# A change to a kernel

A Trainium2 kernel in raw Bass. Each change is traced through the code before it is run; then its result is given, and at the end why.

## The inputs

From the reference program:

~~~python
kernel_name = 'mk_cond_resid_d4_seqx_r8_d8b294'
~~~

The reference program's inputs, by name, type and shape:

~~~text
x: float32 [8, 128, 128]
cond_8: float32 [8, 8]
L0_cond_W_base: float32 [128, 128]
L0_cond_b_base: float32 [128]
L0_cond_As: float32 [8, 16, 128]
L0_cond_Bs: float32 [8, 128, 16]
L1_cond_weight: float32 [8, 128, 128]
L1_cond_mask: float32 [128, 128]
L1_cond_bias: float32 [128]
L2_cond_skill_gate: float32 [8, 128, 512]
L2_cond_skill_up: float32 [8, 128, 512]
L2_cond_skill_down: float32 [8, 512, 128]
L2_cond_shared_gate: float32 [128, 512]
L2_cond_shared_up: float32 [128, 512]
L2_cond_shared_down: float32 [512, 128]
L3_cond_W_up: float32 [8, 256, 128]
L3_cond_b_up: float32 [8, 256]
L3_cond_W_gate: float32 [8, 256, 128]
L3_cond_b_gate: float32 [8, 256]
L3_cond_W_down: float32 [8, 128, 256]
L3_cond_b_down: float32 [8, 128]
~~~

## The kernel

This version passes the check below.

~~~python
import concourse.bass as bass
from concourse import mybir
from contextlib import ExitStack
B, S, C = 8, 128, 128
E = 8
R = 16
I = 512
H = 256
T = I // 128
HC = H // 128
OL = E * C // 128
OH = C // OL
HALF = B // 2
N = HALF * S
TOP_K = 2
SCALING = 32.0 / R
STOP_SCALE = 1.0 / 12
NSH = 2 * T
LOWEST = -3.0e38
WARM = 8
def build(nc, x, cond, w_base, b_base, a_s, b_s, w1, mask, bias1, sk_gate, sk_up, sk_down,
          sh_gate, sh_up, sh_down, w_up, b_up, w_gate, b_gate, w_down, b_down, out):
    fp32, fp32r, i32 = mybir.dt.float32, mybir.dt.float32r, mybir.dt.int32
    ALU, ACT, AX = mybir.AluOpType, mybir.ActivationFunctionType, mybir.AxisListType
    ctx = ExitStack()
    with ctx:
        ctx.enter_context(nc.allow_non_contiguous_dma(reason="columns of biases"))
        def sb(name, shape, dt=fp32):
            return ctx.enter_context(nc.sbuf_tensor(name, shape, dt))
        def sem(name):
            return ctx.enter_context(nc.semaphore(name))
        ident = sb("ident", [128, 128])
        seg = sb("seg", [128, E])
        delta = sb("delta", [128, OH])
        rev = sb("rev", [128, E])
        condb = sb("condb", [128, B * E])
        segcond = sb("segcond", [128, B, E])
        wcol = sb("wcol", [128, B])
        wcol2 = sb("wcol2", [128, B])
        mix1 = sb("mix1", [128, B, OH])
        m1 = sb("m1", [128, B])
        m2 = sb("m2", [128, B])
        eq = sb("eq", [128, B, E])
        val = sb("val", [128, B, E])
        rank = sb("rank", [128, TOP_K, B])
        hot1 = sb("hot1", [128, B, E])
        hot2 = sb("hot2", [128, B, E])
        rest = sb("rest", [128, B, E])
        chosen = sb("chosen", [128, B * TOP_K], i32)
        shifted = sb("shifted", [128, B, E])
        expo = sb("expo", [128, B, E])
        total = sb("total", [128, B])
        rtotal = sb("rtotal", [128, B])
        prob = sb("prob", [128, B, E])
        picked = sb("picked", [128, B, E])
        pk = sb("pk", [128, B, TOP_K])
        pksum = sb("pksum", [128, B])
        rpksum = sb("rpksum", [128, B])
        wnorm = sb("wnorm", [128, B, TOP_K])
        wpart = sb("wpart", [128, B, TOP_K])
        wsel = sb("wsel", [128, B * TOP_K])
        x_in = sb("x_in", [S, B, C])
        a_sb = sb("a_sb", [128, C])
        b_sb = sb("b_sb", [C, 128])
        base_sb = sb("base_sb", [C, C])
        mask_sb = sb("mask_sb", [C, C])
        small_t = sb("small_t", [C, 2, C])
        base_t, mask_t = small_t[:, 0, :], small_t[:, 1, :]
        warm = sb("warm", [128, 128])
        b0col = sb("b0col", [C, 1])
        b1col = sb("b1col", [C, 1])
        w1_sb = sb("w1_sb", [128, OL, C])
        p1 = sb("p1", [C, B, C])
        b_mix = sb("b_mix", [128, B, C])
        p0 = sb("p0", [C, B, C])
        x_t = sb("x_t", [C, B * S])
        x1_t = sb("x1_t", [C, B * S])
        x2_t = sb("x2_t", [C, B * S])
        x2s = sb("x2s", [C, B * S])
        shg = sb("shg", [128, I])
        shu = sb("shu", [128, I])
        shd = sb("shd", [128, T, C])
        shg_h, shg_l = sb("shg_h", [128, I], fp32r), sb("shg_l", [128, I], fp32r)
        shu_h, shu_l = sb("shu_h", [128, I], fp32r), sb("shu_l", [128, I], fp32r)
        shd_h, shd_l = sb("shd_h", [128, T, C], fp32r), sb("shd_l", [128, T, C], fp32r)
        x2_h, x2_l = sb("x2_h", [C, B * S], fp32r), sb("x2_l", [C, B * S], fp32r)
        hid_h, hid_l = sb("hid_h", [128, 3, N], fp32r), sb("hid_l", [128, 3, N], fp32r)
        gate_w = sb("gate_w", [128, 2 * TOP_K, I])
        up_w = sb("up_w", [128, 2 * TOP_K, I])
        down_w = sb("down_w", [128, 2 * TOP_K, T, C])
        gelu = sb("gelu", [128, 2, N])
        hid = sb("hid", [128, 2, N])
        w3 = sb("w3", [128, 2, 3, H])
        w3_t = sb("w3_t", [128, 3, HC, 128])
        bias3 = sb("bias3", [E, 2 * H + C])
        bias_t = sb("bias_t", [128, 2 * HC + 1, E])
        bias_hot = sb("bias_hot", [128, 2 * HC + 1, B, E])
        bsel = sb("bsel", [128, 2 * HC + 1, B])
        x3_t = sb("x3_t", [C, 2, S])
        x3b_t = sb("x3b_t", [C, 2, S])
        half3 = sb("half3", [128, HC, S])
        tanh3 = sb("tanh3", [128, HC, S])
        gate3 = sb("gate3", [128, HC, S])
        hid3 = sb("hid3", [128, HC, S])
        out_sb = sb("out_sb", [S, 2, C])
        bank = [ctx.enter_context(nc.psum_tensor(f"bank{n}", [128, 512], fp32)) for n in range(8)]
        g_ps, u_ps = bank[0:2], bank[2:4]
        shg_ps = [bank[0], bank[1], bank[6]]
        shu_ps = [bank[2], bank[3], bank[4]]
        acc_ps = bank[4]
        sh_acc = [bank[5], bank[7]]
        w3a_ps, w3b_ps = bank[5], bank[6]
        out_ps = bank[6]
        ug3_ps = bank[7]
        cond_in, a_in, b_in, base_in, mask_in = sem("cond_in"), sem("a_in"), sem("b_in"), sem("base_in"), sem("mask_in")
        bias_in, bias3_in = sem("bias_in"), sem("bias3_in")
        x_loaded = [sem("x_loaded0"), sem("x_loaded1")]
        w1_in, shg_in, shu_in, shd_in = sem("w1_in"), sem("shg_in"), sem("shu_in"), sem("shd_in")
        sh_high, sh_low = sem("sh_high"), sem("sh_low")
        x2_high, x2_low, hid_high, hid_low = sem("x2_high"), sem("x2_low"), sem("hid_high"), sem("hid_low")
        pair_in = [sem(f"pair_in{n}") for n in range(2 * TOP_K)]
        w3_in = [sem(f"w3_in{n}") for n in range(2)]
        stored = [sem(f"stored{n}") for n in range(2)]
        pool_step = sem("pool_step")
        consts = sem("consts")
        dve_step = sem("dve_step")
        mix_ready, routed, shifted_ready, expo_ready = sem("mix_ready"), sem("routed"), sem("shifted_ready"), sem("expo_ready")
        warm_ready, wcol_ready = sem("warm_ready"), sem("wcol_ready")
        biast_done, biast_ready = sem("biast_done"), sem("biast_ready")
        xt_done, xt_ready = sem("xt_done"), sem("xt_ready")
        bt_done, smallt_done, smallt_ready = sem("bt_done"), sem("smallt_done"), sem("smallt_ready")
        b_mixed, p0_done, p0_ready = sem("b_mixed"), sem("p0_done"), sem("p0_ready")
        p1_done, p1_ready = sem("p1_done"), sem("p1_ready")
        x1_done, x1_ready = sem("x1_done"), sem("x1_ready")
        x2_done, x2_ready = sem("x2_done"), sem("x2_ready")
        g_done, u_done, gelu_ready, hid_ready, down_done = (
            sem("g_done"), sem("u_done"), sem("gelu_ready"), sem("hid_ready"), sem("down_done"))
        x2s_ready = sem("x2s_ready")
        w3t_done, w3t_ready = sem("w3t_done"), sem("w3t_ready")
        x3_ready, x3b_ready = sem("x3_ready"), sem("x3b_ready")
        ug3_done, half3_ready, tanh3_ready, gate3_ready, hid3_ready = (
            sem("ug3_done"), sem("half3_ready"), sem("tanh3_ready"), sem("gate3_ready"), sem("hid3_ready"))
        out_done, out_ready = sem("out_done"), sem("out_ready")
        def columns(b):
            return bass.DynSlice(b * S, S)
        def at_least(v, n):
            return not isinstance(v, int) or v >= n
        def is_last(b):
            return isinstance(b, int) and b == B - 1
        def w3b_of(b):
            return g_ps[0] if is_last(b) else w3b_ps
        def fills(b, q):
            return (b - q) // 2 + 1
        def shared_parts():
            return ((shg[:, :], shg_h[:, :], shg_l[:, :]), (shu[:, :], shu_h[:, :], shu_l[:, :]),
                    (shd[:, :, :], shd_h[:, :, :], shd_l[:, :, :]))
        block = ctx.enter_context(nc.Block())
        @block.sync
        def _(sp):
            sp.dma_start(condb[:, :], cond.rearrange("b e -> (b e)").partition_broadcast(128)).then_inc(cond_in, 16)
            for h in range(2):
                sp.dma_start(x_in[:, HALF * h:HALF * (h + 1), :],
                             x[HALF * h:HALF * (h + 1), :, :].rearrange("b s c -> s b c")).then_inc(x_loaded[h], 16)
            sp.dma_start(w1_sb[:, :, :], w1.rearrange("g (oh ol) t -> (g oh) ol t", ol=OL)).then_inc(w1_in, 16)
            sp.dma_start(shg[:, :], sh_gate).then_inc(shg_in, 16)
            sp.dma_start(shu[:, :], sh_up).then_inc(shu_in, 16)
            sp.dma_start(shd[:, :, :], sh_down.rearrange("(p t) c -> p t c", t=T)).then_inc(shd_in, 16)
            sp.wait_ge(routed, 1)
            def load_pair(b, k, q, used=None):
                slot = TOP_K * q + k
                e = sp.value_load(chosen[0:1, bass.DynSlice(TOP_K * b + k, 1)], min_val=0, max_val=E - 1)
                if used is not None:
                    sp.wait_ge(down_done, used)
                sp.dma_start(gate_w[:, slot, :],
                             sk_gate[bass.DynSlice(e, 1), :, :].rearrange("o h i -> (o h) i")).then_inc(pair_in[slot], 16)
                sp.dma_start(up_w[:, slot, :],
                             sk_up[bass.DynSlice(e, 1), :, :].rearrange("o h i -> (o h) i")).then_inc(pair_in[slot], 16)
                sp.dma_start(down_w[:, slot, :, :],
                             sk_down[bass.DynSlice(e, 1), :, :].rearrange("o (p t) c -> (o p) t c", t=T)
                             ).then_inc(pair_in[slot], 16)
            def load_w3(b, q, used=None):
                e = sp.value_load(chosen[0:1, bass.DynSlice(TOP_K * b, 1)], min_val=0, max_val=E - 1)
                if used is not None:
                    sp.wait_ge(w3t_done, used)
                for n, w in enumerate((w_up, w_gate)):
                    sp.dma_start(w3[:, q, n, :], w[bass.DynSlice(e, 1), :, :].rearrange("o (p c) d -> (o p) (c d)", c=HC)
                                 ).then_inc(w3_in[q], 16)
                sp.dma_start(w3[:, q, 2, :], w_down[bass.DynSlice(e, 1), :, :].rearrange("o d h -> (o d) h")
                             ).then_inc(w3_in[q], 16)
            def store(b, q):
                sp.wait_ge(out_ready, b + 1)
                sp.dma_start(out[bass.DynSlice(b, 1), :, :].rearrange("o s c -> (o s) c"),
                             out_sb[:, q, :]).then_inc(stored[q], 16)
            def refill(b, q, first=True, second=True, stores=True):
                if first:
                    load_pair(b + 1, 1, 1 - q, NSH + TOP_K * b)
                if stores:
                    store(b - 2, q)
                if first:
                    load_w3(b + 1, 1 - q, 2 * b)
                if second:
                    load_pair(b + 2, 0, q, NSH + TOP_K * b + 1)
            for b in range(2):
                for k in range(TOP_K):
                    load_pair(b, k, b)
                load_w3(b, b)
            refill(0, 0, first=False, stores=False)
            refill(1, 1, stores=False)
            with sp.Fori(1, 3) as j:
                for q in range(2):
                    refill(2 * j + q, q)
            refill(B - 2, 0, second=False)
            store(B - 3, 1)
            store(B - 2, 0)
            store(B - 1, 1)
            for q in range(2):
                sp.wait_ge(stored[q], 16 * (B // 2))
        @block.gpsimd
        def _(pool):
            pool.memset(ident[:, :], 0.0).then_inc(pool_step, 1)
            pool.memset(seg[:, :], 1.0).then_inc(pool_step, 1)
            pool.wait_ge(pool_step, 2)
            pool.affine_select(out=ident[:, :], in_=ident[:, :], compare_op=ALU.not_equal, fill=1.0, base=0,
                               pattern=[[-1, 128]], channel_multiplier=1).then_inc(consts, 1)
            pool.affine_select(out=seg[:, :], in_=seg[:, :], compare_op=ALU.is_ge, fill=0.0, base=0,
                               pattern=[[-R, E]], channel_multiplier=1).then_inc(pool_step, 1)
            pool.wait_ge(pool_step, 3)
            pool.affine_select(out=seg[:, :], in_=seg[:, :], compare_op=ALU.is_ge, fill=0.0, base=R - 1,
                               pattern=[[R, E]], channel_multiplier=-1).then_inc(consts, 1)
            pool.iota(rev[:, :], [[-1, E]], base=E, channel_multiplier=0,
                      allow_small_or_imprecise_dtypes=True).then_inc(consts, 1)
            pool.dma_start(mask_sb[:, :], mask).then_inc(mask_in, 16)
            pool.dma_start(b0col[:, :], b_base.rearrange("(o a) -> o a", a=1)).then_inc(bias_in, 16)
            pool.dma_start(b1col[:, :], bias1.rearrange("(o a) -> o a", a=1)).then_inc(bias_in, 16)
            pool.dma_start(bias3[:, 0:H], b_up).then_inc(bias3_in, 16)
            pool.dma_start(bias3[:, H:2 * H], b_gate).then_inc(bias3_in, 16)
            pool.dma_start(bias3[:, 2 * H:2 * H + C], b_down).then_inc(bias3_in, 16)
            for n, (w, high, low) in enumerate(shared_parts()):
                pool.wait_ge(sh_high, n + 1)
                pool.tensor_tensor(low, w, high.bitcast(fp32), ALU.subtract).then_inc(sh_low, 1)
            for k in range(NSH):
                pool.wait_ge(hid_high, k + 1)
                pool.tensor_tensor(hid_l[:, k % 3, :], hid[:, k % 2, :], hid_h[:, k % 3, :].bitcast(fp32),
                                   ALU.subtract).then_inc(hid_low, 1)
        @block.scalar
        def _(act):
            act.dma_start(b_sb[:, :].rearrange("o (e r) -> o e r", r=R), b_s.rearrange("e o r -> o e r")
                          ).then_inc(b_in, 16)
            act.dma_start(a_sb[:, :], a_s.rearrange("e r c -> (e r) c")).then_inc(a_in, 16)
            act.dma_start(base_sb[:, :], w_base).then_inc(base_in, 16)
            for h in range(2):
                act.wait_ge(xt_done, h + 1)
                act.activation(x_t[:, N * h:N * (h + 1)], bank[h][:, :], ACT.Copy).then_inc(xt_ready, 1)
            act.wait_ge(smallt_done, 1)
            act.activation(small_t[:, :, :].rearrange("p n c -> p (n c)"), bank[7][:, 0:2 * C],
                           ACT.Copy).then_inc(smallt_ready, 1)
            act.wait_ge(shifted_ready, 1)
            act.activation(expo[:, :, :], shifted[:, :, :], ACT.Exp).then_inc(expo_ready, 1)
            for (w, high, _), loaded in zip(shared_parts(), (shg_in, shu_in, shd_in)):
                act.wait_ge(loaded, 16)
                act.activation(high, w, ACT.Copy).then_inc(sh_high, 1)
            act.wait_ge(biast_done, 1)
            act.activation(bias_t[:, :, :].rearrange("p n e -> p (n e)"), bank[7][:, 0:(2 * HC + 1) * E],
                           ACT.Copy).then_inc(biast_ready, 1)
            act.preload_act_table(ACT.Gelu_apprx_tanh)
            def gelu_step(k, n, ps):
                act.wait_ge(g_done, k + 1)
                if at_least(k, 2):
                    act.wait_ge(hid_ready, k - 1)
                act.activation(gelu[:, n, :], ps[:, :], ACT.Gelu_apprx_tanh).then_inc(gelu_ready, 1)
            def copy_out(b, q):
                act.wait_ge(out_done, b + 1)
                if at_least(b, 2):
                    act.wait_ge(stored[q], 16 * (fills(b, q) - 1))
                act.activation(out_sb[:, q, :], out_ps[:, 0:C], ACT.Copy).then_inc(out_ready, 1)
            def copy_w3_up_gate(b):
                act.wait_ge(w3t_done, 2 * b + 1)
                act.activation(w3_t[:, 0:2, :, :].rearrange("p n c d -> p (n c d)"), w3a_ps[:, :],
                               ACT.Copy).then_inc(w3t_ready, 1)
            def copy_w3_down(b):
                act.wait_ge(w3t_done, 2 * b + 2)
                act.activation(w3_t[:, 2, :, :].rearrange("p c d -> p (c d)"), w3b_of(b)[:, H:2 * H],
                               ACT.Copy).then_inc(w3t_ready, 1)
            def tanh_step(b):
                act.wait_ge(half3_ready, HC * (b + 1))
                act.activation(tanh3[:, :, :], half3[:, :, :], ACT.Tanh).then_inc(tanh3_ready, 1)
            def batch(b, q, last=True, before_last=True):
                gelu_step(NSH + TOP_K * b, 0, g_ps[0])
                if before_last:
                    copy_out(b - 2, q)
                if last:
                    copy_w3_up_gate(b - 1)
                gelu_step(NSH + TOP_K * b + 1, 1, g_ps[1])
                if last:
                    copy_w3_down(b - 1)
                    tanh_step(b - 1)
            for k in range(NSH):
                gelu_step(k, k % 2, shg_ps[k % 3])
                act.wait_ge(hid_ready, k + 1)
                if k >= 3:
                    act.wait_ge(down_done, k - 2)
                act.activation(hid_h[:, k % 3, :], hid[:, k % 2, :], ACT.Copy).then_inc(hid_high, 1)
            batch(0, 0, last=False, before_last=False)
            batch(1, 1, before_last=False)
            with act.Fori(1, B // 2) as j:
                for q in range(2):
                    batch(2 * j + q, q)
            copy_w3_up_gate(B - 1)
            tanh_step(B - 1)
            copy_out(B - 2, 0)
            copy_w3_down(B - 1)
            copy_out(B - 1, 1)
        @block.vector
        def _(dve):
            steps = [0]
            def then(ins):
                steps[0] += 1
                ins.then_inc(dve_step, 1)
                dve.wait_ge(dve_step, steps[0])
            def over_e(a):
                return a.unsqueeze(2).broadcast_to([128, B, E])
            def over_b(a):
                return a.unsqueeze(1).broadcast_to([128, B, a.shape[1]])
            dve.memset(warm[:, :], 0.0).then_inc(warm_ready, 1)
            cond3 = condb[:, :].rearrange("p (b e) -> p b e", e=E)
            dve.wait_ge(cond_in, 16)
            dve.wait_ge(consts, 3)
            then(dve.tensor_tensor(segcond[:, :, :], cond3, over_b(seg[:, :]), ALU.mult))
            then(dve.reduce_sum(wcol[:, :], segcond[:, :, :], axis=AX.X))
            then(dve.tensor_scalar(wcol2[:, :], wcol[:, :], SCALING, None, ALU.mult))
            then(dve.reduce_sum(delta[:, :], ident[:, :].rearrange("p (e j) -> p j e", j=OH), axis=AX.X))
            dve.tensor_tensor(mix1[:, :, :], wcol[:, :].unsqueeze(2).broadcast_to([128, B, OH]),
                              over_b(delta[:, :]), ALU.mult).then_inc(mix_ready, 1)
            then(dve.reduce_max(m1[:, :], cond3, axis=AX.X))
            dve.tensor_tensor(shifted[:, :, :], cond3, over_e(m1[:, :]), ALU.subtract).then_inc(shifted_ready, 1)
            dve.wait_ge(bt_done, 1)
            for h in range(2):
                bs = slice(HALF * h, HALF * (h + 1))
                dve.tensor_tensor(b_mix[:, bs, :], bank[2][:, 0:C].unsqueeze(1).broadcast_to([128, HALF, C]),
                                  wcol2[:, bs].unsqueeze(2).broadcast_to([128, HALF, C]), ALU.mult).then_inc(b_mixed, 1)
            dve.wait_ge(smallt_ready, 1)
            for h in range(2):
                dve.wait_ge(p0_done, h + 1)
                dve.tensor_tensor(p0[:, HALF * h:HALF * (h + 1), :], bank[3 + h][:, :].rearrange("c (b o) -> c b o", o=C),
                                  base_t.unsqueeze(1).broadcast_to([C, HALF, C]), ALU.add).then_inc(p0_ready, 1)
            for h in range(2):
                dve.wait_ge(p1_done, h + 1)
                ols = slice(h * (OL // 2), (h + 1) * (OL // 2))
                dve.tensor_tensor(
                    p1[:, :, :].rearrange("t b (oh ol) -> t ol b oh", ol=OL)[:, ols, :, :],
                    bank[5 + h][:, :].rearrange("t (ol b oh) -> t ol b oh", b=B, oh=OH),
                    mask_t.rearrange("t (oh ol) -> t ol oh", ol=OL)[:, ols, :].unsqueeze(2)
                    .broadcast_to([128, OL // 2, B, OH]), ALU.mult).then_inc(p1_ready, 1)
            dve.wait_ge(bias_in, 32)
            for h in range(2):
                dve.wait_ge(x1_done, h + 1)
                dve.wait_ge(xt_ready, h + 1)
                dve.scalar_tensor_tensor(x1_t[:, N * h:N * (h + 1)], bank[h][:, :], b0col[:, 0:1],
                                         x_t[:, N * h:N * (h + 1)], ALU.add, ALU.add).then_inc(x1_ready, 1)
            for h in range(2):
                dve.wait_ge(x2_done, h + 1)
                dve.wait_ge(x1_ready, h + 1)
                for dst, done in ((x2_h, x2_high), (x2_t, x2_ready)):
                    dve.scalar_tensor_tensor(dst[:, N * h:N * (h + 1)], bank[3 + h][:, :], b1col[:, 0:1],
                                             x1_t[:, N * h:N * (h + 1)], ALU.add, ALU.add).then_inc(done, 1)
                dve.wait_ge(x2_ready, h + 1)
                dve.tensor_tensor(x2_l[:, N * h:N * (h + 1)], x2_t[:, N * h:N * (h + 1)],
                                  x2_h[:, N * h:N * (h + 1)].bitcast(fp32), ALU.subtract).then_inc(x2_low, 1)
            def route_first():
                then(dve.tensor_tensor(eq[:, :, :], cond3, over_e(m1[:, :]), ALU.is_equal))
                then(dve.tensor_tensor(val[:, :, :], eq[:, :, :], over_b(rev[:, :]), ALU.mult))
                then(dve.reduce_max(rank[:, 0, :], val[:, :, :], axis=AX.X))
                then(dve.tensor_tensor(hot1[:, :, :], val[:, :, :], over_e(rank[:, 0, :]), ALU.is_equal))
                then(dve.scalar_tensor_tensor(rest[:, :, :], hot1[:, :, :], LOWEST, cond3, ALU.mult, ALU.add))
            def route_second():
                then(dve.reduce_max(m2[:, :], rest[:, :, :], axis=AX.X))
                then(dve.tensor_tensor(eq[:, :, :], rest[:, :, :], over_e(m2[:, :]), ALU.is_equal))
                then(dve.tensor_tensor(val[:, :, :], eq[:, :, :], over_b(rev[:, :]), ALU.mult))
                then(dve.reduce_max(rank[:, 1, :], val[:, :, :], axis=AX.X))
                dve.tensor_scalar(chosen[:, :].rearrange("p (b k) -> p k b", k=TOP_K), rank[:, :, :], -1.0, float(E),
                                  ALU.mult, ALU.add).then_inc(routed, 1)
            def softmax():
                then(dve.tensor_tensor(hot2[:, :, :], val[:, :, :], over_e(rank[:, 1, :]), ALU.is_equal))
                dve.wait_ge(expo_ready, 1)
                then(dve.reduce_sum(total[:, :], expo[:, :, :], axis=AX.X))
                then(dve.reciprocal(rtotal[:, :], total[:, :]))
                then(dve.tensor_tensor(prob[:, :, :], expo[:, :, :], over_e(rtotal[:, :]), ALU.mult))
            def chosen_probabilities():
                for k, hot in enumerate((hot1, hot2)):
                    then(dve.tensor_tensor(picked[:, :, :], prob[:, :, :], hot[:, :, :], ALU.mult))
                    then(dve.reduce_sum(pk[:, :, k], picked[:, :, :], axis=AX.X))
            def expert_weights():
                then(dve.reduce_sum(pksum[:, :], pk[:, :, :], axis=AX.X))
                then(dve.reciprocal(rpksum[:, :], pksum[:, :]))
                then(dve.tensor_tensor(wnorm[:, :, :], pk[:, :, :],
                                       rpksum[:, :].unsqueeze(2).broadcast_to([128, B, TOP_K]), ALU.mult))
                then(dve.tensor_scalar(wpart[:, :, :], wnorm[:, :, :], 1.0 - STOP_SCALE, None, ALU.mult))
                then(dve.scalar_tensor_tensor(wsel[:, :].rearrange("p (b k) -> p b k", k=TOP_K), wnorm[:, :, :],
                                              STOP_SCALE, wpart[:, :, :], ALU.mult, ALU.add))
            def bias_columns():
                dve.wait_ge(biast_ready, 1)
                n = 2 * HC + 1
                then(dve.tensor_tensor(bias_hot[:, :, :, :], bias_t[:, :, :].unsqueeze(2).broadcast_to([128, n, B, E]),
                                       hot1[:, :, :].unsqueeze(1).broadcast_to([128, n, B, E]), ALU.mult))
                then(dve.reduce_sum(bsel[:, :, :], bias_hot[:, :, :, :], axis=AX.X))
            def hidden(k, n, weight=None):
                dve.wait_ge(gelu_ready, k + 1)
                dve.wait_ge(u_done, k + 1)
                if isinstance(k, int) and 2 <= k < NSH + 2:
                    dve.wait_ge(hid_low, k - 1)
                elif at_least(k, 2):
                    dve.wait_ge(down_done, k - 1)
                if weight is None:
                    dve.tensor_tensor(hid[:, n, :], gelu[:, n, :], shu_ps[k % 3][:, :], ALU.mult).then_inc(hid_ready, 1)
                else:
                    dve.scalar_tensor_tensor(hid[:, n, :], gelu[:, n, :], wsel[:, bass.DynSlice(weight, 1)],
                                             u_ps[n][:, :], ALU.mult, ALU.mult).then_inc(hid_ready, 1)
            def add_shared(h):
                dve.wait_ge(down_done, T * (h + 1))
                dve.tensor_tensor(x2s[:, N * h:N * (h + 1)], sh_acc[h][:, :], x2_t[:, N * h:N * (h + 1)],
                                  ALU.add).then_inc(x2s_ready, 1)
            def residual(b, q):
                dve.wait_ge(down_done, NSH + TOP_K * (b + 1))
                if at_least(b, 2):
                    dve.wait_ge(out_done, b - 1)
                dve.tensor_tensor(x3_t[:, q, :], acc_ps[:, 0:S], x2s[:, columns(b)], ALU.add).then_inc(x3_ready, 1)
                dve.wait_ge(x3_ready, b + 1)
                dve.tensor_scalar(x3b_t[:, q, :], x3_t[:, q, :], bsel[:, 2 * HC, bass.DynSlice(b, 1)], None,
                                  ALU.add).then_inc(x3b_ready, 1)
            def hidden3(b):
                dve.wait_ge(ug3_done, b + 1)
                if at_least(b, 1):
                    dve.wait_ge(out_done, b)
                for c in range(HC):
                    dve.tensor_scalar(half3[:, c, :], ug3_ps[:, S * c:S * (c + 1)], bsel[:, c, bass.DynSlice(b, 1)], 0.5,
                                      ALU.add, ALU.mult).then_inc(half3_ready, 1)
                dve.wait_ge(half3_ready, HC * (b + 1))
                for c in range(HC):
                    dve.scalar_tensor_tensor(gate3[:, c, :], ug3_ps[:, S * (HC + c):S * (HC + c + 1)],
                                             bsel[:, HC + c, bass.DynSlice(b, 1)], half3[:, c, :],
                                             ALU.add, ALU.mult).then_inc(gate3_ready, 1)
                dve.wait_ge(gate3_ready, HC * (b + 1))
                dve.wait_ge(tanh3_ready, b + 1)
                dve.scalar_tensor_tensor(hid3[:, :, :], tanh3[:, :, :], 1.0, gate3[:, :, :],
                                         ALU.add, ALU.mult).then_inc(hid3_ready, 1)
            def batch(b, q, last=True):
                hidden(NSH + TOP_K * b, 0, TOP_K * b)
                if last:
                    residual(b - 1, 1 - q)
                hidden(NSH + TOP_K * b + 1, 1, TOP_K * b + 1)
                if last:
                    hidden3(b - 1)
            nothing = lambda: None
            between = [route_first, route_second, softmax, chosen_probabilities, expert_weights, bias_columns,
                       lambda: add_shared(0), nothing]
            for k in range(NSH):
                hidden(k, k % 2)
                between[k]()
            batch(0, 0, last=False)
            add_shared(1)
            batch(1, 1)
            with dve.Fori(1, B // 2) as j:
                for q in range(2):
                    batch(2 * j + q, q)
            residual(B - 1, 1)
            hidden3(B - 1)
        @block.tensor
        def _(pe):
            pe.wait_ge(warm_ready, 1)
            for _ in range(WARM):
                pe.matmul(bank[6][:, 0:128], warm[:, :], warm[:, :], start=True, stop=True)
            pe.wait_ge(consts, 1)
            pe.wait_ge(b_in, 16)
            pe.transpose(bank[2][:, 0:128], b_sb[:, :], ident[:, :]).then_inc(bt_done, 1)
            for h in range(2):
                pe.wait_ge(x_loaded[h], 16)
                for n in range(HALF):
                    mm = pe.transpose(bank[h][:, S * n:S * (n + 1)], x_in[:, HALF * h + n, :], ident[:, :])
                mm.then_inc(xt_done, 1)
            pe.wait_ge(base_in, 16)
            pe.transpose(bank[7][:, 0:C], base_sb[:, :], ident[:, :])
            pe.wait_ge(mask_in, 16)
            pe.transpose(bank[7][:, C:2 * C], mask_sb[:, :], ident[:, :]).then_inc(smallt_done, 1)
            pe.wait_ge(a_in, 16)
            for h in range(2):
                pe.wait_ge(b_mixed, h + 1)
                pe.matmul(bank[3 + h][:, :], a_sb[:, :], b_mix[:, HALF * h:HALF * (h + 1), :].rearrange("p b o -> p (b o)"),
                          start=True, stop=True).then_inc(p0_done, 1)
            pe.wait_ge(mix_ready, 1)
            pe.wait_ge(w1_in, 16)
            for h in range(2):
                for a in range(OL // 2):
                    mm = pe.matmul(bank[5 + h][:, 128 * a:128 * (a + 1)], w1_sb[:, h * (OL // 2) + a, :],
                                   mix1[:, :, :].rearrange("p b j -> p (b j)"), start=True, stop=True)
                mm.then_inc(p1_done, 1)
            for h in range(2):
                pe.wait_ge(p0_ready, h + 1)
                pe.wait_ge(xt_ready, h + 1)
                for n in range(HALF):
                    b = HALF * h + n
                    mm = pe.matmul(bank[h][:, S * n:S * (n + 1)], p0[:, b, :], x_t[:, columns(b)], start=True, stop=True)
                mm.then_inc(x1_done, 1)
            pe.wait_ge(bias3_in, 48)
            pe.wait_ge(smallt_ready, 1)
            for n in range(2 * HC + 1):
                rows = bias3[:, 2 * H:2 * H + C] if n == 2 * HC else \
                    bias3[:, H * (n // HC) + n % HC:H * (n // HC + 1):HC]
                mm = pe.transpose(bank[7][:, E * n:E * (n + 1)], rows, ident[0:E, 0:E])
            mm.then_inc(biast_done, 1)
            pe.wait_ge(p1_ready, 2)
            for h in range(2):
                pe.wait_ge(x1_ready, h + 1)
                for n in range(HALF):
                    b = HALF * h + n
                    mm = pe.matmul(bank[3 + h][:, S * n:S * (n + 1)], p1[:, b, :], x1_t[:, columns(b)],
                                   start=True, stop=True)
                mm.then_inc(x2_done, 1)
            shared_products = ((shg_ps, shg_h, shg_l, g_done), (shu_ps, shu_h, shu_l, u_done))
            def shared_high(k, m):
                h, t, n = k // T, k % T, k % 3
                ps, w_h, w_l, _ = shared_products[m]
                if k >= 3:
                    pe.wait_ge(hid_ready, k - 2)
                if k in (1, 2):
                    pe.wait_ge(x2_ready, k)
                if t == 0:
                    pe.wait_ge(x2_high, h + 1)
                if k == 0:
                    pe.wait_ge(sh_high, m + 1)
                    pe.wait_ge(sh_low, m + 1)
                high = x2_h[:, N * h:N * (h + 1)]
                pe.matmul(ps[n][:, :], w_h[:, t:I:T], high, start=True, stop=False)
                pe.matmul(ps[n][:, :], w_l[:, t:I:T], high, start=False, stop=False)
            def shared_low(k, m):
                h, t, n = k // T, k % T, k % 3
                ps, w_h, _, done = shared_products[m]
                if t == 0:
                    pe.wait_ge(x2_low, h + 1)
                pe.matmul(ps[n][:, :], w_h[:, t:I:T], x2_l[:, N * h:N * (h + 1)], start=False, stop=True).then_inc(done, 1)
            def shared_down(k):
                h, t, n = k // T, k % T, k % 3
                if k == 0:
                    pe.wait_ge(sh_low, 3)
                pe.wait_ge(hid_high, k + 1)
                pe.matmul(sh_acc[h][:, :], shd_h[:, t, :], hid_h[:, n, :], start=(t == 0), stop=False)
                pe.matmul(sh_acc[h][:, :], shd_l[:, t, :], hid_h[:, n, :], start=False, stop=False)
                pe.wait_ge(hid_low, k + 1)
                pe.matmul(sh_acc[h][:, :], shd_h[:, t, :], hid_l[:, n, :], start=False, stop=(t == T - 1)
                          ).then_inc(down_done, 1)
            def gate_up(b, k, q):
                slot, step = TOP_K * q + k, NSH + TOP_K * b + k
                pe.wait_ge(pair_in[slot], fills(b, q) * 48)
                pe.wait_ge(hid_ready, step - 1)
                for ps, w, done in ((g_ps[k], gate_w, g_done), (u_ps[k], up_w, u_done)):
                    for t in range(T):
                        mm = pe.matmul(ps[:, S * t:S * (t + 1)], w[:, slot, t:I:T], x2_t[:, columns(b)],
                                       start=True, stop=True)
                    mm.then_inc(done, 1)
            def down(b, k, q):
                slot, step = TOP_K * q + k, NSH + TOP_K * b + k
                pe.wait_ge(hid_ready, step + 1)
                if k == 0 and at_least(b, 1):
                    pe.wait_ge(x3_ready, b)
                for t in range(T):
                    mm = pe.matmul(acc_ps[:, 0:S], down_w[:, slot, t, :], hid[:, k, S * t:S * (t + 1)],
                                   start=(k == 0 and t == 0), stop=(k == TOP_K - 1 and t == T - 1))
                mm.then_inc(down_done, 1)
            def turn_w3_up_gate(b, q):
                pe.wait_ge(w3_in[q], fills(b, q) * 48)
                if not at_least(b, 1):
                    pe.wait_ge(x2s_ready, 1)
                else:
                    pe.wait_ge(w3t_ready, 2 * b - 1)
                for n in range(2):
                    for c in range(HC):
                        mm = pe.transpose(w3a_ps[:, 128 * (HC * n + c):128 * (HC * n + c + 1)],
                                          w3[:, q, n, C * c:C * (c + 1)], ident[:, :])
                mm.then_inc(w3t_done, 1)
            def turn_w3_down(b, q):
                if is_last(b):
                    pe.wait_ge(hid_ready, NSH + TOP_K * B - 1)
                elif at_least(b, 1):
                    pe.wait_ge(out_ready, b)
                for c in range(HC):
                    mm = pe.transpose(w3b_of(b)[:, H + 128 * c:H + 128 * (c + 1)], w3[:, q, 2, c:H:HC], ident[:, :])
                mm.then_inc(w3t_done, 1)
            def up_gate3(b, q):
                pe.wait_ge(w3t_ready, 2 * b + 1)
                pe.wait_ge(x3_ready, b + 1)
                if not at_least(b, 1):
                    pe.wait_ge(x2s_ready, 2)
                else:
                    pe.wait_ge(gate3_ready, HC * b)
                for n in range(2):
                    for c in range(HC):
                        mm = pe.matmul(ug3_ps[:, S * (HC * n + c):S * (HC * n + c + 1)], w3_t[:, n, c, :],
                                       x3_t[:, q, :], start=True, stop=True)
                mm.then_inc(ug3_done, 1)
            def down3(b, q):
                pe.wait_ge(x3b_ready, b + 1)
                pe.wait_ge(w3t_ready, 2 * b + 2)
                pe.matmul(out_ps[:, 0:C], x3b_t[:, q, :], ident[:, :], is_transpose=True, start=True, stop=False)
                pe.wait_ge(hid3_ready, b + 1)
                for c in range(HC):
                    mm = pe.matmul(out_ps[:, 0:C], hid3[:, c, :], w3_t[:, 2, c, :], start=False, stop=(c == HC - 1))
                mm.then_inc(out_done, 1)
            def batch(b, q, last=True, before_last=True):
                gate_up(b, 0, q)
                if last:
                    down(b - 1, 1, 1 - q)
                if before_last:
                    down3(b - 2, q)
                if last:
                    turn_w3_up_gate(b - 1, 1 - q)
                gate_up(b, 1, q)
                if last:
                    turn_w3_down(b - 1, 1 - q)
                    up_gate3(b - 1, 1 - q)
                down(b, 0, q)
            shared_high(0, 0)
            shared_high(0, 1)
            shared_high(1, 0)
            shared_low(0, 0)
            shared_low(0, 1)
            shared_high(1, 1)
            shared_low(1, 0)
            shared_low(1, 1)
            for k in range(2, NSH):
                for part in (shared_high, shared_low):
                    for m in range(2):
                        part(k, m)
                if k >= 3:
                    shared_down(k - 3)
            gate_up(0, 0, 0)
            shared_down(NSH - 3)
            gate_up(0, 1, 0)
            shared_down(NSH - 2)
            shared_down(NSH - 1)
            down(0, 0, 0)
            batch(1, 1, before_last=False)
            with pe.Fori(1, B // 2) as j:
                for q in range(2):
                    batch(2 * j + q, q)
            down(B - 1, 1, 1)
            turn_w3_up_gate(B - 1, 1)
            up_gate3(B - 1, 1)
            down3(B - 2, 0)
            turn_w3_down(B - 1, 1)
            down3(B - 1, 1)
_INS = ['x', 'cond_8', 'L0_cond_W_base', 'L0_cond_b_base', 'L0_cond_As', 'L0_cond_Bs', 'L1_cond_weight',
        'L1_cond_mask', 'L1_cond_bias', 'L2_cond_skill_gate', 'L2_cond_skill_up', 'L2_cond_skill_down',
        'L2_cond_shared_gate', 'L2_cond_shared_up', 'L2_cond_shared_down', 'L3_cond_W_up', 'L3_cond_b_up',
        'L3_cond_W_gate', 'L3_cond_b_gate', 'L3_cond_W_down', 'L3_cond_b_down']
def kernel(**inputs):
    import numpy as _np
    import concourse.bacc as _bacc
    from concourse import mybir as _mybir
    from concourse.bass_utils import run_bass_kernel_spmd as _run
    nc = _bacc.Bacc("TRN2", target_bir_lowering=False, num_devices=1)
    arrays, args = {}, []
    for name in _INS:
        a = _np.ascontiguousarray(inputs[name])
        arrays[f"in_{name}"] = a
        args.append(nc.dram_tensor(f"in_{name}", a.shape, _mybir.dt.from_np(a.dtype), kind="ExternalInput").ap())
    args.append(nc.dram_tensor("out_x", (B, S, C), _mybir.dt.float32, kind="ExternalOutput").ap())
    build(nc, *args)
    return _run(nc, [arrays], core_ids=[0]).results[0]["out_x"]
~~~

## The check

Each version is built for the chip and then run in the instruction-level simulator with its race detector on. The run must end, and the outputs must be finite and agree with the reference within bounds. A version can fail by a data race, a semaphore race, a deadlock, NaN or inf, wrong values, a read of memory that it has not written, or a refusal by the build. The simulator fills memory that was never written with NaN and refuses most reads of bytes that still belong to an earlier tile.

## Change 1, to the kernel above

~~~diff
--- before.py
+++ after.py
@@ -91,7 +91,8 @@
         gelu = sb("gelu", [128, 2, N])
         hid = sb("hid", [128, 2, N])
         w3 = sb("w3", [128, 2, 3, H])
-        w3_t = sb("w3_t", [128, 3, HC, 128])
+        w3_t = sb("w3_t", [128, 2, HC, 128])
+        w3d_t = sb("w3d_t", [128, 2, HC, C])
         bias3 = sb("bias3", [E, 2 * H + C])
         bias_t = sb("bias_t", [128, 2 * HC + 1, E])
         bias_hot = sb("bias_hot", [128, 2 * HC + 1, B, E])
@@ -275,11 +276,11 @@
                 act.activation(out_sb[:, q, :], out_ps[:, 0:C], ACT.Copy).then_inc(out_ready, 1)
             def copy_w3_up_gate(b):
                 act.wait_ge(w3t_done, 2 * b + 1)
-                act.activation(w3_t[:, 0:2, :, :].rearrange("p n c d -> p (n c d)"), w3a_ps[:, :],
+                act.activation(w3_t[:, :, :, :].rearrange("p n c d -> p (n c d)"), w3a_ps[:, :],
                                ACT.Copy).then_inc(w3t_ready, 1)
-            def copy_w3_down(b):
+            def copy_w3_down(b, q):
                 act.wait_ge(w3t_done, 2 * b + 2)
-                act.activation(w3_t[:, 2, :, :].rearrange("p c d -> p (c d)"), w3b_of(b)[:, H:2 * H],
+                act.activation(w3d_t[:, q, :, :].rearrange("p c d -> p (c d)"), w3b_of(b)[:, H:2 * H],
                                ACT.Copy).then_inc(w3t_ready, 1)
             def tanh_step(b):
                 act.wait_ge(half3_ready, HC * (b + 1))
@@ -292,23 +293,27 @@
                     copy_w3_up_gate(b - 1)
                 gelu_step(NSH + TOP_K * b + 1, 1, g_ps[1])
                 if last:
-                    copy_w3_down(b - 1)
+                    copy_w3_down(b - 1, 1 - q)
                     tanh_step(b - 1)
-            for k in range(NSH):
-                gelu_step(k, k % 2, shg_ps[k % 3])
+            def round_hidden(k):
                 act.wait_ge(hid_ready, k + 1)
                 if k >= 3:
                     act.wait_ge(down_done, k - 2)
                 act.activation(hid_h[:, k % 3, :], hid[:, k % 2, :], ACT.Copy).then_inc(hid_high, 1)
+            gelu_step(0, 0, shg_ps[0])
+            for k in range(1, NSH):
+                gelu_step(k, k % 2, shg_ps[k % 3])
+                round_hidden(k - 1)
+            round_hidden(NSH - 1)
             batch(0, 0, last=False, before_last=False)
             batch(1, 1, before_last=False)
             with act.Fori(1, B // 2) as j:
                 for q in range(2):
                     batch(2 * j + q, q)
             copy_w3_up_gate(B - 1)
+            copy_w3_down(B - 1, 1)
+            copy_out(B - 2, 0)
             tanh_step(B - 1)
-            copy_out(B - 2, 0)
-            copy_w3_down(B - 1)
             copy_out(B - 1, 1)
         @block.vector
         def _(dve):
@@ -338,6 +343,11 @@
                 bs = slice(HALF * h, HALF * (h + 1))
                 dve.tensor_tensor(b_mix[:, bs, :], bank[2][:, 0:C].unsqueeze(1).broadcast_to([128, HALF, C]),
                                   wcol2[:, bs].unsqueeze(2).broadcast_to([128, HALF, C]), ALU.mult).then_inc(b_mixed, 1)
+            then(dve.tensor_tensor(eq[:, :, :], cond3, over_e(m1[:, :]), ALU.is_equal))
+            then(dve.tensor_tensor(val[:, :, :], eq[:, :, :], over_b(rev[:, :]), ALU.mult))
+            then(dve.reduce_max(rank[:, 0, :], val[:, :, :], axis=AX.X))
+            then(dve.tensor_tensor(hot1[:, :, :], val[:, :, :], over_e(rank[:, 0, :]), ALU.is_equal))
+            then(dve.scalar_tensor_tensor(rest[:, :, :], hot1[:, :, :], LOWEST, cond3, ALU.mult, ALU.add))
             dve.wait_ge(smallt_ready, 1)
             for h in range(2):
                 dve.wait_ge(p0_done, h + 1)
@@ -366,12 +376,6 @@
                 dve.wait_ge(x2_ready, h + 1)
                 dve.tensor_tensor(x2_l[:, N * h:N * (h + 1)], x2_t[:, N * h:N * (h + 1)],
                                   x2_h[:, N * h:N * (h + 1)].bitcast(fp32), ALU.subtract).then_inc(x2_low, 1)
-            def route_first():
-                then(dve.tensor_tensor(eq[:, :, :], cond3, over_e(m1[:, :]), ALU.is_equal))
-                then(dve.tensor_tensor(val[:, :, :], eq[:, :, :], over_b(rev[:, :]), ALU.mult))
-                then(dve.reduce_max(rank[:, 0, :], val[:, :, :], axis=AX.X))
-                then(dve.tensor_tensor(hot1[:, :, :], val[:, :, :], over_e(rank[:, 0, :]), ALU.is_equal))
-                then(dve.scalar_tensor_tensor(rest[:, :, :], hot1[:, :, :], LOWEST, cond3, ALU.mult, ALU.add))
             def route_second():
                 then(dve.reduce_max(m2[:, :], rest[:, :, :], axis=AX.X))
                 then(dve.tensor_tensor(eq[:, :, :], rest[:, :, :], over_e(m2[:, :]), ALU.is_equal))
@@ -451,8 +455,8 @@
                 if last:
                     hidden3(b - 1)
             nothing = lambda: None
-            between = [route_first, route_second, softmax, chosen_probabilities, expert_weights, bias_columns,
-                       lambda: add_shared(0), nothing]
+            between = [route_second, softmax, chosen_probabilities, expert_weights, bias_columns,
+                       lambda: add_shared(0), nothing, nothing]
             for k in range(NSH):
                 hidden(k, k % 2)
                 between[k]()
@@ -602,7 +606,7 @@
                 pe.matmul(out_ps[:, 0:C], x3b_t[:, q, :], ident[:, :], is_transpose=True, start=True, stop=False)
                 pe.wait_ge(hid3_ready, b + 1)
                 for c in range(HC):
-                    mm = pe.matmul(out_ps[:, 0:C], hid3[:, c, :], w3_t[:, 2, c, :], start=False, stop=(c == HC - 1))
+                    mm = pe.matmul(out_ps[:, 0:C], hid3[:, c, :], w3d_t[:, q, c, :], start=False, stop=(c == HC - 1))
                 mm.then_inc(out_done, 1)
             def batch(b, q, last=True, before_last=True):
                 gate_up(b, 0, q)
@@ -641,11 +645,11 @@
             with pe.Fori(1, B // 2) as j:
                 for q in range(2):
                     batch(2 * j + q, q)
+            turn_w3_up_gate(B - 1, 1)
+            turn_w3_down(B - 1, 1)
             down(B - 1, 1, 1)
-            turn_w3_up_gate(B - 1, 1)
+            down3(B - 2, 0)
             up_gate3(B - 1, 1)
-            down3(B - 2, 0)
-            turn_w3_down(B - 1, 1)
             down3(B - 1, 1)
 _INS = ['x', 'cond_8', 'L0_cond_W_base', 'L0_cond_b_base', 'L0_cond_As', 'L0_cond_Bs', 'L1_cond_weight',
         'L1_cond_mask', 'L1_cond_bias', 'L2_cond_skill_gate', 'L2_cond_skill_up', 'L2_cond_skill_down',
~~~

### Trace

1. The hunks in order.
 - SBUF: `w3_t` shrinks from 3 to 2 planes. A new `w3d_t [128, 2, HC, C]` is added.
 - ACT copies: `copy_w3_up_gate` writes the whole of `w3_t`. `copy_w3_down(b, q)` writes `w3d_t[:, q]`.
 - ACT shared phase: rounding is split into `round_hidden(k)` and runs one step late, after `gelu_step(k+1)`.
 - ACT tail: the order becomes up_gate(7), w3_down(7), copy_out(6), tanh(7), copy_out(7).
 - DVE: the five `route_first` ops move ahead of the `smallt_ready` wait. `between` shifts one earlier, so `add_shared(0)` runs after `hidden(5)`.
 - PE: `down3` reads `w3d_t[:, q]`.
 - PE tail: the order becomes turn_up_gate(7), turn_down(7), down(7,1), down3(6), up_gate3(7), down3(7).

2. Space. With I=512, HC=2, C=128, the old `w3_t` took 3072 B per partition. The two new tensors take 2048 B each, so growth is 1 KiB. The total is about 135 KiB, far under roughly 208 KiB. `w3_t[:, :, :, :]` flattens to 512 columns, equal to bank 5's width. `w3d_t[:, q]` flattens to 256, equal to `H:2H`.

3. Who writes `w3d_t` before each read? In `batch(b, q)` ACT runs `copy_w3_down(b - 1, 1 - q)`, and b-1 has parity 1-q. PE reads with `down3(b - 2, q)`, parity q. For b=2 the read is slot 0, written in batch 1 as `copy_w3_down(0, 0)`, and `down3(0)` waits `w3t_ready >= 2`. The tail calls (7,1), (6,0) and (7,1) have matching parities. Every read has a writer.

4. Is a slot of `w3d_t` overwritten early? copy_w3_down(b) waits `w3t_done >= 2b+2`, set by turn_w3_down(b). down3(b-2) precedes that turn on PE, and the Trainium skill's TensorE page says matmuls complete in program order. In the tail, copy_w3_down(7) writes slot 1, last read by down3(5) in batch 7. The pending down3(6) reads slot 0. This closes on the second slot. `w3_t` is rewritten for b=7 after `w3t_done >= 15`, whose turn follows up_gate3(6) on PE.

5. Can the delayed rounding deadlock? `round_hidden(k-1)` needs hid_ready k and, for k-1>=3, down_done k-3. Take k=4: gelu_step(4) needs g_done 5 and hid_ready 3. PE's shared_high(4) needs hid_ready 2. PE loop 3 ends in shared_down(0), needing hid_high 1, and round_hidden(0) ran after gelu_step(1). hidden(2) needs hid_low 1, also available. Then round_hidden(3) needs down_done 1, from shared_down(0). At the end, round_hidden(7) needs down_done 5, from shared_down(4) at PE k=7. That needs hid_high 5, from round_hidden(4), earlier on ACT. No cycle appears.

6. Are `hid` and `hid_h` still protected? hidden(k) writes `hid[k%2]` after `hid_low >= k-1`. Pool's subtraction k-2 waited hid_high k-1, so both readers are past. `hid_h[k%3]` keeps `down_done >= k-2`. GpSimd writes `hid_l` after that hid_high. Closed.

7. The early routing. `rev` is the third increment of consts, and DVE has `dve.wait_ge(consts, 3)`. `m1` was waited through `then`. Each op is followed by its own `dve_step` wait, and counts follow emission order. `val` and `eq` are not rewritten until route_second. route_second reads `rest` after its wait. softmax at k=1 waits expo_ready, which ACT issues before any shared rounding. bias_columns at k=4 waits biast_ready, also earlier on ACT.

8. `add_shared(0)` after hidden(5) waits down_done 4. That is shared_down(3), issued at PE k=6, where shared_high(6) needs hid_ready 4; six exist. It needs hid_high 4 from round_hidden(3), which precedes gelu_step(5), and hid_low 4. It does not block.

9. The tail's PSUM and counts. turn_up_gate(7) writes bank 5 after w3t_ready 13, so copy_up_gate(6) has read it. It raises w3t_done to 15. turn_down(7) writes bank 0 columns H:2H after hid_ready 23, so gelu and hidden 22 are past. It raises w3t_done to 16. ACT meets 15, then 16. down(7,1) needs hid_ready 24, which DVE batch 7 gives. residual(7) needs down_done 24 and out_done 6. hidden3(7) needs ug3_done 8 and out_done 7. copy_out(6) needs stored[0] 48, from stores 0, 2 and 4. The tail can run to its end.

10. Who orders bank 6 columns 0:C between copy_out(6), an ACT read, and down3(7), a PE write? In ordinary batches turn_w3_down(b) waits `out_ready >= b` before down3(b). For b=7 the branch taken is `pe.wait_ge(hid_ready, NSH + TOP_K * B - 1)`, with no out_ready wait. Before the change, ACT ran copy_out(6) before copy_w3_down(7). Then `pe.wait_ge(w3t_ready, 2 * b + 2)`, which is 16, carried the ordering.

11. Now copy_w3_down(7) comes before copy_out(6), so w3t_ready 16 may be met while copy_out(6) has not started. Could another wait close it? down3(7) begins with x3b_ready 8: residual(7) waits down_done 24 and out_done 6, neither touching out_ready 7. up_gate3(7), ahead on PE, waits w3t_ready 15, x3_ready 8 and gate3_ready 14; gate3_ready 14 belongs to hidden3(6). None depends on copy_out(6).

12. Could hid3_ready 8 close it? It needs tanh3_ready 8, and tanh(7) follows copy_out(6) on ACT, so it does carry the order. But that wait stands after `pe.matmul(out_ps[:, 0:C], x3b_t[:, q, :], ident[:, :], is_transpose=True, ...)`. The transpose has already been issued to bank 6. It is unordered with `act.activation(out_sb[:, q, :], out_ps[:, 0:C], ...)` of b=6. By the PSUM page of the Trainium skill, a TensorE write and a ScalarE read of one bank and quadrant at once is a collision.

13. Weighing. The shared phase, routing, slot parity and counts hold. The one fault is the lost edge from copy_out(6) to the x3b transpose of down3(7). In time, up_gate3(7)'s four matmuls may separate them, so the values could still be right. A detector that follows semaphore order should nevertheless report bank 6. The forecast is a data race in the tail.

Verdict before the run: it fails with a data race (chance of passing: 9 in 100).

### Result

The version failed with a data race.

~~~text
PsumBankConflict: PSUM bank conflict (core 0): PE WRITE(bank6) and the earlier Activation READ(bank6) both use PSUM bank 6, partitions 0-31, and nothing orders them: the earlier instruction is Activation instruction #73 and engine PE is only synchronized with Activation instructions through #72.
Prior Instruction I-649 : ACT Activation wait:S[stored0]>=48 out=[dt.float32@out_sb_set:[[256, 128], [1, 128]]] in=[dt.float32@bank6_set:[[512, 128], [1, 128]], 0, 1, 0] func=ActivationFunctionType.Copy  update:S[out_ready]++1
Current Instruction I-1470 :  PE Matmult wait:S[w3t_ready]>=16 out=[dt.float32@bank6_set:[[512, 128], [1, 128]]] in=[dt.float32@ident_set:[[128, 128], [1, 128]], dt.float32@x3b_t_set+128:[[256, 128], [1, 128]]] start_tensor_calc=True stop_tensor_calc=False is_transpose=True tile_size=(128, 128) tile_position=(0, 0) 
~~~

## Trying a fix

Steps 10 to 12 found this fault. I-649, Activation instruction #73, is copy_out(6), the read behind stored0 48; I-1470 is down3(7)'s transpose into bank 6. Its w3t_ready 16 syncs PE only through #72, copy_w3_down(7). A repair needs out_ready 7 before that transpose.

~~~diff
--- before.py
+++ after.py
@@ -651,4 +651,5 @@
             down3(B - 2, 0)
             up_gate3(B - 1, 1)
+            pe.wait_ge(out_ready, B - 1)
             down3(B - 1, 1)
 _INS = ['x', 'cond_8', 'L0_cond_W_base', 'L0_cond_b_base', 'L0_cond_As', 'L0_cond_Bs', 'L1_cond_weight',
~~~

out_ready reaches 7 when copy_out(6) has read bank 6, so the transpose follows the read. That copy needs out_done 7 from down3(6), earlier on PE, and stored[0] 48 from earlier stores, so no cycle arises. The eighth increment follows out_done 8, after the new wait, so the count is safe. The tail's new order stays. A fault hidden behind the first is the remaining risk, and a small one. Chance of passing: 94 in 100.

The patched version passed the check.

The run confirms that the wait for `out_ready` 7 orders the bank 6 read before the transpose and that the tail still ends; the patched version was not run on a chip. The patch cures the fault and keeps the change whole. It gives up only an overlap of the two accesses that the bank does not allow. Putting `copy_out(B - 2, 0)` back before `copy_w3_down(B - 1, 1)` would also mend it, but takes back part of the ACT order.

## Why change 1 failed

The deciding rule is in the Trainium skill's PSUM page: a TensorE write and a ScalarE read of one bank and quadrant must be kept apart in time. Before the change, ACT's queue order made the later copy's semaphore count prove the earlier read too.

That page says an overlap raises `PSUM_COLLISION` and mostly gives the reader wrong data, so a chip is exposed. Whether these two overlap in time was not run.

The trace in hindsight. The forecast was right, and by the true cause. Steps 10 to 12 decided it, and they hold: they named both accesses and showed which waits come too early or too late to order them.

Recounted, space is 138312 B, about 135 KiB.

The patched version differs from the failing one only by the added wait. Its pass therefore also settles, for the simulator, the doubts closed in steps 4 to 9 on slot parity, delayed rounding, early routing and the tail's counts. Step 13's remark that the matmuls may separate the accesses in time stays open.

To carry over. When copies on one engine are reordered, check for each whether another engine's wait on a later copy's semaphore was also the only proof that an earlier copy had finished reading its PSUM bank. Check the peeled last trip separately where a branch such as `is_last` replaces the loop's wait.
